# Hardware loops on every engine replaced by Python-unrolled loops in the cross-attention and FFN kernel

A Trainium2 kernel in raw Bass, reviewed for correctness before it was run.

## The reference

~~~python
import numpy as np
import jax
import jax.numpy as jnp
def _softmax(x, axis=-1):
    return jax.nn.softmax(x, axis=axis)
def _gelu(x):
    return jax.nn.gelu(x, approximate=True)
def _silu(x):
    return jax.nn.silu(x)
def _sigmoid(x):
    return jax.nn.sigmoid(x)
def _layernorm(x, axis=-1, eps=1e-05):
    m = jnp.mean(x, axis=axis, keepdims=True)
    v = jnp.var(x, axis=axis, keepdims=True)
    return (x - m) / jnp.sqrt(v + eps)
def _scatter_add(tgt, idx, src, axis=0):
    return tgt.at[idx].add(src)
def _segment_sum(src, seg, n):
    return jax.ops.segment_sum(src, seg, n)
kernel_name = 'mk_xattn_ffn_d1_seqx_r4_9cdcb7'
def setup_inputs(seed: int=0):
    np.random.seed(seed)
    _w = jnp.asarray
    def _rec_inputs():
        import jax
        import jax.numpy as jnp
        _rk = jax.random.key(seed)
        x = -0.0003929 + 0.9999 * jax.random.normal(jax.random.fold_in(_rk, 1), (16, 128, 1024), jnp.float32)
        _lenS = 128 - jax.random.randint(jax.random.fold_in(_rk, 7), (16,), 0, max(1, 128 // 4) + 1, jnp.int32)
        _lenS2 = 128 - jax.random.randint(jax.random.fold_in(_rk, 8), (16,), 0, max(1, 128 // 4) + 1, jnp.int32)
        _ctx_4096P = jax.random.normal(jax.random.fold_in(_rk, 11), (16, 16, 1024), jnp.float32)
        _ctx_4096c = jax.random.dirichlet(jax.random.fold_in(_rk, 511), 0.3 * jnp.ones((16,), jnp.float32), (16, 128))
        _ctx_4096t = jnp.einsum('bsk,bkd->bsd', _ctx_4096c, _ctx_4096P)
        _ctx_4096t = _ctx_4096t * jax.lax.rsqrt(jnp.mean(jnp.square(_ctx_4096t)) + 1e-12) * 0.953939
        ctx_4096 = 2.81802e-05 + 1.00001 * (_ctx_4096t + 0.3 * jax.random.normal(jax.random.fold_in(_rk, 611), (16, 128, 1024), jnp.float32))
        return (x, ctx_4096)
    x, ctx_4096 = _rec_inputs()
    def _L0_xattn_setup():
        import jax, jax.numpy as jnp
        import numpy as np
        EMB_DIM = 128
        HEADS = 8
        key = jax.random.key(seed)
        kq, kk, kv = jax.random.split(key, 3)
        B, C, N = (8, EMB_DIM, 1024)
        q = jax.random.normal(kq, (B, C, N), dtype=jnp.float32)
        k = jax.random.normal(kk, (B, C, N), dtype=jnp.float32)
        v = jax.random.normal(kv, (B, C, N), dtype=jnp.float32)
        return {'q': q, 'k': k, 'v': v}
    _L0_xattn_all = _L0_xattn_setup()
    _L0_xattn_in = {k: v for k, v in _L0_xattn_all.items() if k in ()}
    del _L0_xattn_all
    def _L0_ffn_setup():
        import jax, jax.numpy as jnp
        import numpy as np
        NF4 = jnp.array([-1.0, -0.6961928009986877, -0.5250730514526367, -0.39491748809814453, -0.28444138169288635, -0.18477343022823334, -0.09105003625154495, 0.0, 0.07958029955625534, 0.16093020141124725, 0.24611230194568634, 0.33791524171829224, 0.44070982933044434, 0.5626170039176941, 0.7229568362236023, 1.0], dtype=jnp.float32)
        BLOCK = 64
        def dequant_nf4(codes, scales):
            out_dim, in_dim = codes.shape
            vals = NF4[codes].reshape(out_dim, in_dim // BLOCK, BLOCK)
            return (vals * scales[:, :, None]).reshape(out_dim, in_dim)
        key = jax.random.key(seed)
        ks = jax.random.split(key, 7)
        H, I = (1024, 2752)
        B, S = (4, 512)
        return {'x': jax.random.normal(ks[0], (B, S, H), dtype=jnp.float32), 'gate_codes': jax.random.randint(ks[1], (I, H), 0, 16, dtype=jnp.int32), 'gate_scales': jax.random.uniform(ks[2], (I, H // BLOCK), dtype=jnp.float32) * 0.02, 'up_codes': jax.random.randint(ks[3], (I, H), 0, 16, dtype=jnp.int32), 'up_scales': jax.random.uniform(ks[4], (I, H // BLOCK), dtype=jnp.float32) * 0.02, 'down_codes': jax.random.randint(ks[5], (H, I), 0, 16, dtype=jnp.int32), 'down_scales': jax.random.uniform(ks[6], (H, I // BLOCK), dtype=jnp.float32) * 0.02}
    _L0_ffn_all = _L0_ffn_setup()
    _L0_ffn_in = {k: v for k, v in _L0_ffn_all.items() if k in ('gate_codes', 'gate_scales', 'up_codes', 'up_scales', 'down_codes', 'down_scales')}
    del _L0_ffn_all
    return {'x': x, 'ctx_4096': ctx_4096, 'L0_ffn_gate_codes': _L0_ffn_in['gate_codes'], 'L0_ffn_gate_scales': _L0_ffn_in['gate_scales'], 'L0_ffn_up_codes': _L0_ffn_in['up_codes'], 'L0_ffn_up_scales': _L0_ffn_in['up_scales'], 'L0_ffn_down_codes': _L0_ffn_in['down_codes'], 'L0_ffn_down_scales': _L0_ffn_in['down_scales']}
def reference(x, ctx_4096, L0_ffn_gate_codes, L0_ffn_gate_scales, L0_ffn_up_codes, L0_ffn_up_scales, L0_ffn_down_codes, L0_ffn_down_scales):
    import jax
    import jax.numpy as jnp
    def _L0_xattn_ref(q, k, v):
        import jax, jax.numpy as jnp
        import numpy as np
        EMB_DIM = 128
        HEADS = 8
        B, C, N = q.shape
        H = HEADS
        dh = C // H
        qh = q.transpose(0, 2, 1).reshape(B, N, H, dh)
        kh = k.transpose(0, 2, 1).reshape(B, N, H, dh)
        vh = v.transpose(0, 2, 1).reshape(B, N, H, dh)
        qh = jax.nn.softmax(qh, axis=3)
        kh = jax.nn.softmax(kh, axis=1)
        kvs = jnp.einsum('bnhd,bnhe->bhde', kh, vh)
        out = jnp.einsum('bnhd,bhde->bnhe', qh, kvs)
        return out.transpose(0, 2, 3, 1).reshape(B, C, N)
    def _L0_ffn_ref(x, gate_codes, gate_scales, up_codes, up_scales, down_codes, down_scales):
        import jax, jax.numpy as jnp
        import numpy as np
        NF4 = jnp.array([-1.0, -0.6961928009986877, -0.5250730514526367, -0.39491748809814453, -0.28444138169288635, -0.18477343022823334, -0.09105003625154495, 0.0, 0.07958029955625534, 0.16093020141124725, 0.24611230194568634, 0.33791524171829224, 0.44070982933044434, 0.5626170039176941, 0.7229568362236023, 1.0], dtype=jnp.float32)
        BLOCK = 64
        def dequant_nf4(codes, scales):
            out_dim, in_dim = codes.shape
            vals = NF4[codes].reshape(out_dim, in_dim // BLOCK, BLOCK)
            return (vals * scales[:, :, None]).reshape(out_dim, in_dim)
        Wg = dequant_nf4(gate_codes, gate_scales)
        Wu = dequant_nf4(up_codes, up_scales)
        Wd = dequant_nf4(down_codes, down_scales)
        gate = jnp.einsum('bsh,ih->bsi', x, Wg)
        up = jnp.einsum('bsh,ih->bsi', x, Wu)
        inter = jax.nn.silu(gate) * up
        return jnp.einsum('bsi,hi->bsh', inter, Wd)
    x = x + _L0_xattn_ref(_layernorm(x, axis=-1), ctx_4096, ctx_4096)
    x = x + _L0_ffn_ref(_layernorm(x, axis=-1), L0_ffn_gate_codes, L0_ffn_gate_scales, L0_ffn_up_codes, L0_ffn_up_scales, L0_ffn_down_codes, L0_ffn_down_scales)
    return x
_drawn_inputs = setup_inputs
def setup_inputs(seed=0):
    import zlib
    import numpy as np
    out = dict(_drawn_inputs(seed))
    spreads = {}
    factors = {'L0_ffn_gate_scales': 8.0, 'L0_ffn_up_scales': 8.0, 'L0_ffn_down_scales': 8.0}
    for name, (base, spread) in spreads.items():
        noise = np.random.default_rng([zlib.crc32(name.encode()), seed]).standard_normal(out[name].shape)
        drawn = base * np.exp(spread * noise) if base else spread * noise
        out[name] = jnp.asarray(drawn.astype(out[name].dtype))
    for name, factor in factors.items():
        out[name] = (out[name] * factor).astype(out[name].dtype)
    return out
~~~

## The kernel before

This version passed the check below.

Parts that the change does not touch are left out, as marked.

~~~python
from contextlib import ExitStack
import concourse.bass as bass
from concourse import mybir
F32 = mybir.dt.float32
F32R = mybir.dt.float32r
I32 = mybir.dt.int32
BF16 = mybir.dt.bfloat16
ALU = mybir.AluOpType
ACT = mybir.ActivationFunctionType
AX = mybir.AxisListType
P = 128
HEADS = 8
BLOCK = 64
EPS = 1e-5
WIDE = 512
XS = 4
LR = 4
LINES = [(0.30380716919898987, 1.1266502141952515), (0.1301555633544922, 0.12570476531982422),
         (0.09966795146465302, 0.014562471769750118), (0.09105003625154495, 0.0),
         (0.08134990185499191, -0.0017696022987365723), (0.09180294722318649, -0.02929653413593769),
         (0.12190717458724976, -0.16882604360580444), (0.2770431637763977, -1.2163453102111816)]
CENTRE = 7.0
# ... lines 23 to 43 left out
def xattn_ffn(nc, x, ctx, gu_codes, gu_scales, d_codes, d_scales, out):
    B, C, N = x.shape
    T = B * C
    GU = gu_codes.shape[0]
    KT = d_codes.shape[0]
    HT = N // P
    TB = T // WIDE
    TT = T // P
    HALF = P // 2
    QT = WIDE // P
    FULL = KT - 1
    ITEM = HT * P
    assert C == P and ITEM == N and GU == 2 * FULL + 1 and N == 2 * WIDE and T == TB * WIDE
    assert QT == XS and B % XS == 0 and B >= 2 * XS and FULL % 2 == 1 and TB == 4
    NI = GU + KT
    x1_dram = nc.dram_tensor("x1_scratch", (B, P, N), F32).ap()
    wd_dram = nc.dram_tensor("wd_scratch", (KT, P, N), F32).ap()
    inter_dram = nc.dram_tensor("inter_scratch", (TT, P, KT, P), F32).ap()
    with ExitStack() as st:
        def sb(name, shape, dt):
            return st.enter_context(nc.sbuf_tensor(name, shape, dt))
        def sem(name):
            return st.enter_context(nc.semaphore(name))
        with nc.sbuf_tensor("early1", [P, 2 * HT * T], F32) as early1, nc.sbuf_tensor("early2", [P, 8 * ITEM], F32) as early2:
# ... lines 68 to 70 left out
        F = sb("F", [P, 15 * N], F32)
# ... lines 72 to 93 left out
        banks = [st.enter_context(nc.psum_tensor(f"bank{i}", [P, 2, WIDE], F32)) for i in range(4)]
# ... lines 95 to 114 left out
        SLICES = B // XS
        SL = N // SLICES
# ... lines 117 to 123 left out
        HW = KT * WIDE
        IT = KT * P
        wdh, wdl = [R1[:, 0:2 * HW].rearrange("p (k q n) -> p k q n", k=KT, q=2)[:, :, q] for q in range(2)]
        WB = 2 * HT * WIDE // (2 * WIDE)
        ih = [R2[:, 0:IT], R1[:, 2 * HW:2 * HW + IT]]
        il = [R1[:, 2 * HW + IT:2 * HW + 2 * IT], R1[:, 2 * HW + 2 * IT:2 * HW + 3 * IT]]
        FS = 15
# ... lines 131 to 139 left out
        GROUPS = [(0, 4), (4, 8), (8, 12), (12, FS), (FS, FS + 2), (FS + 2, FS + 4), (FS + 4, FS + 6), (FS + 6, KT)]
# ... lines 141 to 161 left out
        w_ready, wh_ready, wl_ready = sem("w_ready"), sem("wh_ready"), sem("wl_ready")
        wd_stored = [sem(f"wd_stored{s}") for s in range(2)]
        gate_done, up_done, silu_ready = sem("gate_done"), sem("up_done"), sem("silu_ready")
        blocks_done = sem("blocks_done")
        up_copied = sem("up_copied")
        inter_stored = [sem(f"inter_stored{s}") for s in range(2)]
        stage_in = [sem(f"stage_in{g}") for g in range(len(GROUPS))]
        wdh_ready, wdl_ready = sem("wdh_ready"), sem("wdl_ready")
        inter_in = [sem(f"inter_in{s}") for s in range(2)]
        late_in = [sem(f"late_in{s}") for s in range(2)]
        x1_in = [sem(f"x1_in{s}") for s in range(2)]
        ih_ready, il_ready = sem("ih_ready"), sem("il_ready")
        ih_first, il_first = sem("ih_first"), sem("il_first")
        down_step, y_ready = sem("down_step"), sem("y_ready")
        y_stored = [sem(f"y_stored{s}") for s in range(2)]
        dve_step = sem("dve_step")
        pool_step = sem("pool_step")
        NCONST = 3
        LOOPS = B // XS - 1
        PAIRS = FULL // 2
        TILES = 2 * TT
        def batch(p, k, d):
            if isinstance(p, int) and not 0 <= p * XS + k - d < B:
                return None
            return Batch(p, k - d)
        def mixer(engine, turn, stages):
            for k in range(XS):
                turn(0, k)
            with engine.Fori(0, LOOPS) as p:
                for k in range(XS, 2 * XS):
                    turn(p, k)
            for k in range(XS, XS + stages - 1):
                turn(LOOPS, k)
        def tokens_of(v, b):
            cols = slice(b.xslot * P, (b.xslot + 1) * P)
            if isinstance(b.n, int):
                return v[:, b.xround, :, cols]
            return v[:, bass.ds(b.xround, 1), :, cols].rearrange("p o t n -> p (o t) n")
        def slice_at(p, k):
            g = p + k // XS
            return (None if isinstance(g, int) and g >= SLICES else g), k % XS
        def columns(v, g):
            return v[:, :, g * SL:(g + 1) * SL] if isinstance(g, int) else v[:, :, bass.ds(g * SL, SL)]
        block = st.enter_context(nc.Block())
        @block.sync
        def _(sp):
            def load_codes(slot, src):
                sp.dma_start(codes[slot], src).then_inc(codes_in[slot], 16)
            def load_scales(slot, src):
                for h in range(2):
                    sp.dma_start(scales[slot][h * BLOCK:(h + 1) * BLOCK, :],
                                 src[h:h + 1, :].to_broadcast([BLOCK, ITEM])).then_inc(scales_in[slot], 16)
            def at(a, i):
                return a[i] if isinstance(i, int) else a[bass.ds(i, 1)].rearrange("o p n -> (o p) n")
            def load_item(n, slot, cod, scl, i):
                wait(sp, code7_ready, n - 1)
                load_codes(slot, at(cod, i))
# ... lines 219 to 232 left out
                    load_ctx(b)
                if old:
                    sp.dma_start(at(x1_dram, old.n), x1[old.slot]).then_inc(x1_free[old.slot], 16)
            load_x(Batch(0, 0))
            load_ctx(Batch(0, 0))
            sp.dma_start(fcodes, gu_codes[0:2].rearrange("i p n -> p i n")).then_inc(fcodes_in, 16)
            load_x(Batch(0, 1))
            load_ctx(Batch(0, 1))
            for i in range(2):
                for h in range(2):
                    sp.dma_start(fscales[h * BLOCK:(h + 1) * BLOCK, i, :],
                                 gu_scales[i][h:h + 1, :].to_broadcast([BLOCK, ITEM])).then_inc(fscales_in, 16)
            mixer(sp, mixer_turn, XS)
            load_codes(0, d_codes[0])
            sp.wait_ge(ctx_turned, B)
            sp.wait_ge(expk_ready, B)
            load_codes(1, gu_codes[2])
            sp.wait_ge(x1_free[0], 16 + B // 2 * 16)
            sp.wait_ge(x2_ready, B - 1)
            load_scales(0, d_scales[0])
            mixer_turn(LOOPS, 2 * XS - 1)
            sp.wait_ge(x1_free[1], 16 + B // 2 * 16)
            sp.wait_ge(x2_ready, B)
            load_scales(1, gu_scales[2])
            def store_block(c, tb, rows=None):
                s = tb % 2
                sp.wait_ge(blocks_done, c * TB + tb + 1 + TB)
                if rows is None:
                    dst = inter_dram[tb * QT:(tb + 1) * QT, :, bass.ds(c, 1), :].rearrange("q p o n -> p (q o) n")
                    sp.dma_start(dst, inter[s].rearrange("p (q n) -> p q n", q=QT)).then_inc(inter_stored[s], 16)
                    return
                for a in range(2):
                    dst = inter_dram[tb * QT:(tb + 1) * QT, a * HALF:(a + 1) * HALF, c, :].rearrange("q p n -> p q n")
                    sp.dma_start(dst, inter[s][0:HALF, :].rearrange("p (q n) -> p q n", q=QT)).then_inc(inter_stored[s], 16)
            def store_wd(c, par):
                sp.wait_ge(w_ready, c * 3 + 3)
                sp.dma_start(at(wd_dram, c), w[par]).then_inc(wd_stored[par], 16)
            with sp.Fori(0, PAIRS) as p:
                for j in range(2):
                    c = p * 2 + j
                    n = p * 6 + 2 + 3 * j
                    load_item(n + 2, j, gu_codes, gu_scales, c * 2 + 3)
                    store_wd(c, j)
                    store_block(c, 0)
                    load_item(n + 3, 1 - j, d_codes, d_scales, c + 1)
                    store_block(c, 1)
                    load_item(n + 4, j, gu_codes, gu_scales, c * 2 + 4)
                    store_block(c, 2)
                    store_block(c, 3)
            def load_stage(half, g):
                a, b = GROUPS[g]
                src = wd_dram[a:b, :, half * WIDE:(half + 1) * WIDE].rearrange("k p n -> p k n")
                if a < FS:
                    dst = F[:, a * WIDE:b * WIDE].rearrange("p (k n) -> p k n", n=WIDE)
                else:
                    r = rest[a - FS]
                    dst = R2[:, r:r + (b - a) * WIDE].bitcast(F32).rearrange("p (k n) -> p k n", n=WIDE)
                sp.dma_start(dst, src).then_inc(stage_in[g], 16)
            def load_tile(t, slot, half, cols=(0, KT)):
                g = t + half * TT
                wait(sp, il_ready, g - 1)
                a, b = cols
                dst = it[slot][:, a * P:b * P].rearrange("p (k n) -> p k n", n=P)
                src = inter_dram[t] if isinstance(t, int) else \
                    inter_dram[bass.ds(t, 1)].rearrange("o p k n -> (o p) k n")
                sp.dma_start(dst, src[:, a:b, :]).then_inc(inter_in[slot], 16)
            c = FULL - 1
            load_item(NI - 1, 0, d_codes, d_scales, KT - 1)
# ... lines 301 to 327 left out
            sp.wait_ge(gate_done, TB * KT)
            load_stage(0, 7)
            for s in range(2):
                sp.wait_ge(inter_stored[s], 16 * (2 * FULL + 4))
            for t in range(2):
                sp.dma_start(it[t][:, FS * P:].rearrange("p (k n) -> p k n", n=P),
                             inter_dram[t, :, FS:, :]).then_inc(late_in[t], 16)
            def load_x1(t, slot, half):
                sp.dma_start(xo[slot], at(x1_dram, t)[:, half * WIDE:(half + 1) * WIDE]).then_inc(x1_in[slot], 16)
            def store_y(t, slot, half):
                sp.wait_ge(y_ready, t + half * TT + 1)
                sp.dma_start(at(out, t)[:, half * WIDE:(half + 1) * WIDE], yo[slot]).then_inc(y_stored[slot], 16)
            def tile_pair(q, half):
                for s in range(2):
                    t = q * 2 + s
                    load_tile(t, s, half)
                    store_y(t - 2, s, half)
                    load_x1(t, s, half)
            for half in range(2):
                for t in range(2):
                    if half:
                        load_tile(t, t, half)
                        store_y(TT - 2 + t, t, half - 1)
                    load_x1(t, t, half)
                tile_pair(1, half)
                if half == 0:
                    for g in range(len(GROUPS)):
                        load_stage(1, g)
                with sp.Fori(2, TT // 2) as q:
                    tile_pair(q, half)
            for s in range(2):
                store_y(TT - 2 + s, s, 1)
            for s in range(2):
                sp.wait_ge(y_stored[s], 16 * TT)
        @block.gpsimd
        def _(pool):
            own = Steps(pool_step)
            m = [own.mark(nc.gpsimd.memset(a, v)) for a, v in
                 ((ident[:, :], 0.0), (headmask[:, :], 1.0), (headsel[:, :], 1.0), (halfneg[:, :], -0.5), (one[:, :], 1.0), (eps[:, :], EPS))]
            pool.wait_ge(pool_step, m[-1])
            nc.gpsimd.affine_select(out=ident[:, :], in_=ident[:, :], compare_op=ALU.not_equal, fill=1.0, base=0,
                                    pattern=[[-1, P]], channel_multiplier=1).then_inc(consts_ready, 1)
            D = P // HEADS
            for a, cols in ((headmask[:, :].rearrange("p (h d) -> p h d", h=HEADS), D), (headsel[:, :].unsqueeze(2), 1)):
                k = own.mark(nc.gpsimd.affine_select(out=a, in_=a, compare_op=ALU.is_ge, fill=0.0, base=0,
                                                     pattern=[[-D, HEADS], [0, cols]], channel_multiplier=1))
                pool.wait_ge(pool_step, k)
                nc.gpsimd.affine_select(out=a, in_=a, compare_op=ALU.is_ge, fill=0.0, base=D - 1,
                                        pattern=[[D, HEADS], [0, cols]], channel_multiplier=-1).then_inc(consts_ready, 1)
            def inverse_root(mv_ready, n, dst, mid, src, mid_ready, ready):
                pool.wait_ge(mv_ready, n + 1)
                nc.gpsimd.tensor_tensor(mid, src, eps[:, :], ALU.add).then_inc(mid_ready, 1)
                pool.wait_ge(mid_ready, n + 1)
                nc.gpsimd.tensor_tensor(dst, mid, halfneg[:, :], ALU.pow).then_inc(ready, 1)
            def mixer_turn(p, k):
                a, b, c = batch(p, k, 0), batch(p, k, 3), batch(p, k, 1)
                g, j = slice_at(p, k)
# ... lines 385 to 423 left out
        def _(act):
# ... lines 425 to 464 left out
                if c:
                    act.wait_ge(nmr2_ready, c.n + 1)
                    nc.scalar.activation(x2, x1[c.slot], ACT.Identity, bias=nmr2[:, :], scale=rstd2[:, :]).then_inc(x2_ready, 1)
            mixer(act, mixer_turn, 2)
            def silu_of(c, tb):
                act.wait_ge(gate_done, c * TB + tb + 1)
                act.wait_ge(blocks_done, c * TB + tb - 1 + TB)
                nc.scalar.activation(silu[tb % 2], banks[tb][:, 0, :], ACT.Silu).then_inc(silu_ready, 1)
            def chunk_pair(p, first=0):
                for j in range(2):
                    c = p * 2 + j
                    n = p * 6 + 2 + 3 * j
                    if j >= first:
                        lines_of(act, n, j)
                    silu_of(c, 0)
                    lines_of(act, n + 1, 1 - j)
                    silu_of(c, 1)
                    lines_of(act, n + 2, j, lambda: hi_of(n + 1, 1 - j, c + 1, 0, 1 - j))
                    hi_of(n + 2, j, c + 1, 1, 1 - j)
                    silu_of(c, 2)
                    silu_of(c, 3)
            def last_turns():
                mixer_turn(LOOPS, XS + 1)
                mixer_turn(LOOPS, XS + 2)
            act.wait_ge(kv_done, B)
            act.wait_ge(rden_turned, B)
            lines_of(act, 2, 0, last_turns)
            chunk_pair(0, 1)
            with act.Fori(1, PAIRS) as p:
                chunk_pair(p)
            c = FULL - 1
            lines_of(act, NI - 3, 0)
            silu_of(c, 0)
            lines_of(act, NI - 2, 1)
            hi_of(NI - 2, 1, FULL, 0, 1)
            silu_of(c, 1)
            lines_of(act, NI - 1, 0)
            silu_of(c, 2)
            silu_of(c, 3)
            def last_block(tb):
                s = tb % 2
                act.wait_ge(gate_done, FULL * TB + tb + 1)
                act.wait_ge(blocks_done, FULL * TB + tb - 1 + TB)
                nc.scalar.activation(silu[s][0:HALF, :], banks[tb][0:HALF, 0, :], ACT.Silu).then_inc(silu_ready, 1)
                act.wait_ge(inter_stored[s], 16 * (2 * FULL + 2 * (tb // 2)))
                nc.scalar.copy(inter[s][0:HALF, :], banks[tb][HALF:P, 0, :]).then_inc(up_copied, 1)
            def split_weights(half, a=0, b=KT):
                for k in range(a, b):
                    for g, (start, _) in enumerate(GROUPS):
                        if start == k:
                            act.wait_ge(stage_in[g], 16 * (half + 1))
                    if half:
                        act.wait_ge(down_step, KT * (TT - 1) + k + 1)
                    nc.scalar.copy(wdh[:, k, :], stage[k]).then_inc(wdh_ready, 1)
            def split_tile(g, slot, uses):
                act.wait_ge(inter_in[slot], uses)
                wait(act, down_step, (g - 1) * KT)
                nc.scalar.copy(ih[slot], it[slot]).then_inc(ih_ready, 1)
            last_block(0)
            split_weights(0, 0, WB // 2)
            last_block(1)
            split_weights(0, WB // 2, WB + WB // 2)
            last_block(2)
            act.wait_ge(inter_in[0], 16)
            act.wait_ge(up_done, FULL * TB)
            nc.scalar.copy(ih[0][:, 0:FS * P], it[0][:, 0:FS * P]).then_inc(ih_first, 1)
            last_block(3)
            split_weights(0, WB + WB // 2, FS)
            act.wait_ge(inter_in[1], 16)
            nc.scalar.copy(ih[1][:, 0:FS * P], it[1][:, 0:FS * P]).then_inc(ih_first, 1)
            split_weights(0, FS, KT)
            for t in range(2):
                act.wait_ge(late_in[t], 16)
                nc.scalar.copy(ih[t][:, FS * P:], it[t][:, FS * P:]).then_inc(ih_ready, 1)
            for half in range(2):
                g0, u0 = half * TT, 16 * half * TT // 2
                if half:
                    split_tile(g0, 0, u0 + 16)
                    split_weights(half)
                    split_tile(g0 + 1, 1, u0 + 16)
                with act.Fori(0, TT // 2 - 1) as q:
                    for s in range(2):
                        split_tile(q * 2 + (g0 + 2 + s), s, q * 16 + (u0 + 32))
        @block.vector
        def _(dve):
            own = Steps(dve_step)
            def after(token):
                dve.wait_ge(dve_step, token)
            for i in range(TB):
                nc.vector.memset(credit[:, i:i + 1], 0.0).then_inc(blocks_done, 1)
            for s in range(2):
                nc.vector.memset(credit[:, TB + s:TB + s + 1], 0.0).then_inc(x1_free[s], 16)
            def centre(s, uses):
                dve.wait_ge(codes_in[s], uses)
                nc.vector.tensor_scalar(code7[s], codes[s], CENTRE, None, ALU.subtract).then_inc(code7_ready, 1)
            def merge(n, s, uses, middle=None, w_free=None):
                at = lambda q: lines[q % LR]
                vt = nc.vector
                dve.wait_ge(line_ready, n * 8 + 2)
                vt.scalar_tensor_tensor(low, at(0), 0.0, at(1), ALU.min, ALU.min).then_inc(lines_merged, 1)
                for q in (2, 3):
                    dve.wait_ge(line_ready, n * 8 + q + 1)
                    dve.wait_ge(lines_merged, n * 6 + q - 1)
                    vt.tensor_tensor(low, low, at(q), ALU.min).then_inc(lines_merged, 1)
                if middle:
                    middle()
                dve.wait_ge(line_ready, n * 8 + 6)
                vt.tensor_tensor(high, at(4), at(5), ALU.max).then_inc(lines_merged, 1)
                for q in (6, 7):
# ... lines 574 to 593 left out
            def fmerge(g, j, i):
                if g is None or j not in (1, 2):
                    return
                dst, op = (flow, ALU.min) if j == 1 else (fhigh, ALU.max)
                dve.wait_ge(fline_ready, g * 8 + (j - 1) * LR + i + 2)
                if i == 0:
                    wait(dve, fsum_ready, g)
                    m = nc.vector.scalar_tensor_tensor(dst, flines[0], 0.0, flines[1], op, op)
                else:
                    dve.wait_ge(fmerged, g * 6 + (j - 1) * 3 + i)
                    m = nc.vector.tensor_tensor(dst, dst, flines[i + 1], op)
                m.then_inc(fmerged, 1)
            def mixer_turn(p, k):
# ... lines 607 to 651 left out
                wait(dve, inter_stored[tb % 2], c * 32 + 16 * (tb // 2))
                nc.vector.tensor_tensor(inter[tb % 2], silu[tb % 2], banks[tb][:, 1, :], ALU.mult).then_inc(blocks_done, 1)
            centre(0, 32)
            mixer_turn(LOOPS, XS + 2)
            def chunk_pair(p):
                for j in range(2):
                    c = p * 2 + j
                    n = p * 6 + 2 + 3 * j
                    def uses(i):
                        return p * 48 + 16 * ((2 + 3 * j + i) // 2 + 1)
                    def after_low():
                        if isinstance(n, int) and n == 2:
                            mixer_turn(LOOPS, XS + 3)
                        centre(1 - j, uses(1))
                    def after_low_3():
                        dve.wait_ge(w_ready, n + 2)
                        lo_of(c * 2 + 2, 1 - j, 0, 1 - j)
                        centre(1 - j, uses(3))
                    merge(n, j, uses(0), after_low)
                    block_out(c, 0)
                    merge(n + 1, 1 - j, uses(1), lambda: centre(j, uses(2)))
                    block_out(c, 1)
                    merge(n + 2, j, uses(2), after_low_3, (wd_stored[j], p * 16 + 16))
                    dve.wait_ge(w_ready, n + 3)
                    lo_of(c * 2 + 3, j, 1, 1 - j)
                    block_out(c, 2)
                    block_out(c, 3)
            chunk_pair(0)
            with dve.Fori(1, PAIRS) as p:
                own.enter(p, 6, first=1)
                chunk_pair(p)
            own.leave(PAIRS)
            c = FULL - 1
            def loads(n):
                return 16 * (n // 2 + 1)
            merge(NI - 3, 0, loads(NI - 3), lambda: centre(1, loads(NI - 2)))
            block_out(c, 0)
            merge(NI - 2, 1, loads(NI - 2), lambda: centre(0, loads(NI - 1)))
            dve.wait_ge(w_ready, NI - 1)
            lo_of(2 * FULL, 1, 0, 1)
            block_out(c, 1)
            merge(NI - 1, 0, loads(NI - 1), None, (wd_stored[0], 16 * (FULL // 2 + 1)))
            block_out(c, 2)
            block_out(c, 3)
            def last_block(tb):
                s = tb % 2
                dve.wait_ge(silu_ready, FULL * TB + tb + 1)
                dve.wait_ge(up_copied, tb + 1)
                nc.vector.tensor_tensor(inter[s][0:HALF, :], inter[s][0:HALF, :], silu[s][0:HALF, :], ALU.mult).then_inc(blocks_done, 1)
            def split_weights(half, a=0, b=KT):
                for k in range(a, b):
                    dve.wait_ge(wdh_ready, half * KT + k + 1)
                    nc.vector.tensor_tensor(wdl[:, k, :], stage[k], wdh[:, k, :].bitcast(F32), ALU.subtract).then_inc(wdl_ready, 1)
            def lo_of_tile(slot, a=0, b=FULL):
                cols = slice(a * P, b * P)
                return nc.vector.tensor_tensor(il[slot][:, cols], it[slot][:, cols], ih[slot].bitcast(F32)[:, cols], ALU.subtract)
            def lo_last(slot):
# ... lines 709 to 714 left out
                lo_last(slot)
            def tile_out(g, slot, uses):
                dve.wait_ge(down_step, (g + 1) * KT)
                dve.wait_ge(x1_in[slot], uses)
                wait(dve, y_stored[slot], uses - 16)
                nc.vector.tensor_tensor(yo[slot], xo[slot], banks[slot][:, 0, :], ALU.add).then_inc(y_ready, 1)
            for tb, (a, b) in enumerate(((0, WB // 2), (WB // 2, WB + WB // 2), (0, 0), (WB + WB // 2, FS))):
                last_block(tb)
                split_weights(0, a, b)
            for t in range(2):
                dve.wait_ge(ih_first, t + 1)
                lo_of_tile(t, 0, FS).then_inc(il_first, 1)
            split_weights(0, FS, KT)
            for half in range(2):
                g0 = half * TT
                if half:
                    split_tile(g0, 0)
                    split_weights(half)
                    tile_out(g0 - 1, 1, 16 * (TT // 2))
                    split_tile(g0 + 1, 1)
                else:
                    for t in range(2):
                        dve.wait_ge(ih_ready, t + 1)
                        lo_of_tile(t, FS)
                        lo_last(t)
                tile_out(g0, 0, 16 * (half * TT // 2 + 1))
                split_tile(g0 + 2, 0)
                tile_out(g0 + 1, 1, 16 * (half * TT // 2 + 1))
                with dve.Fori(0, TT // 2 - 2) as q:
                    for s in range(2):
                        g = q * 2 + (g0 + 3 + s)
                        split_tile(g, 1 - s)
                        tile_out(g - 1, s, q * 16 + 16 * (half * TT // 2 + 2))
                split_tile(g0 + TT - 1, 1)
                tile_out(g0 + TT - 2, 0, 16 * (half + 1) * TT // 2)
            tile_out(TILES - 1, 1, 16 * TT)
        @block.tensor
        def _(pe):
            def turn_tiles(dst, src):
                for t in range(HT):
                    i = pe.transpose(dst[:, t * P:(t + 1) * P], src[:, t * P:(t + 1) * P], ident[:, :])
                return i
            def mixer_turn(p, k):
                a, b, c = [batch(p, k, i) for i in range(3)]
                if a:
                    pe.wait_ge(ctx_in[a.slot], (a.round + 1) * 16)
                    wait(pe, expkT_ready, a.n)
                    turn_tiles(pCtxT, cs[a.slot]).then_inc(ctx_turned, 1)
                if b:
                    pe.wait_ge(rdenw_ready, b.n + 1)
                    wait(pe, x1_ready, b.n)
                    turn_tiles(pRdenT, rdenw).then_inc(rden_turned, 1)
                if a:
                    pe.wait_ge(expq_ready, a.n + 1)
                    wait(pe, rden_ready, a.n)
                    for t in range(HT):
                        i = pe.matmul(pDen[:, t * HEADS:(t + 1) * HEADS], expq[a.slot][:, t * P:(t + 1) * P], headsel[:, :],
# ... lines 772 to 795 left out
            mixer(pe, mixer_turn, 2)
            def products(dst, par, g, tb):
                for t in range(HT):
                    hi, lo = (wgu[:, par, q, g, t * P:(t + 1) * P] for q in range(2))
                    pe.matmul(dst, hi, xh[:, tb, t, :], start=(t == 0), stop=False)
                    pe.matmul(dst, hi, xl[:, tb, t, :], start=False, stop=False)
                    i = pe.matmul(dst, lo, xh[:, tb, t, :], start=False, stop=(t == HT - 1))
                return i
            def gate(c, par, tb):
                pe.wait_ge(blocks_done, c * TB + tb + 1)
                if tb == 0:
                    pe.wait_ge(wl_ready, c * 2 + 1)
                products(banks[tb][:, 0, :], par, 0, tb).then_inc(gate_done, 1)
            def up(c, par, tb):
                if tb == 0:
                    pe.wait_ge(wl_ready, c * 2 + 2)
                products(banks[tb][:, 1, :], par, 1, tb).then_inc(up_done, 1)
            def chunk(c, par, first=0):
                for tb in range(first, TB):
                    gate(c, par, tb)
                    up(c, par, tb)
            pe.wait_ge(xl_ready, QT)
            pe.wait_ge(expkT_ready, B)
            pe.wait_ge(fwl_ready, SLICES)
            gate(0, 0, 0)
            mixer_turn(LOOPS, XS + 1)
            up(0, 0, 0)
            pe.wait_ge(rden_ready, B)
            pe.wait_ge(kvs_ready, B)
            pe.wait_ge(x1_ready, B)
            pe.wait_ge(xl_ready, B)
            chunk(0, 0, 1)
            with pe.Fori(0, PAIRS) as p:
                for j in range(2):
                    chunk(p * 2 + (1 + j), 1 - j)
            for tb in range(TB):
                pe.wait_ge(blocks_done, FULL * TB + tb + 1)
                pe.wait_ge(wl_ready, GU)
                products(banks[tb][:, 0, :], 1, 0, tb).then_inc(gate_done, 1)
            def tile(g, slot, half, first=False, k0=0):
                pe.wait_ge(il_ready, g + 1)
                wait(pe, y_ready, g - 1)
                dst = banks[slot][:, 0, :]
                for k in range(k0, KT):
                    if first:
                        pe.wait_ge(wdl_ready, half * KT + k + 1)
                    h, l = (v[slot][:, k * P:(k + 1) * P] for v in (ih, il))
                    if k < FULL:
                        pe.matmul(dst, h, wdh[:, k, :], start=(k == 0), stop=False)
                        pe.matmul(dst, h, wdl[:, k, :], start=False, stop=False)
                        i = pe.matmul(dst, l, wdh[:, k, :], start=False, stop=False)
                    else:
                        pe.matmul(dst, h, wdh[:, k, :], start=False, stop=False)
                        i = pe.matmul(dst, h, wdl[:, k, :], start=False, stop=True)
                    i.then_inc(down_step, k0 + 1 if k == k0 else 1)
            def first_part(t):
                dst, h, l = banks[t][:, 0, :], ih[t], il[t]
                pe.wait_ge(blocks_done, FULL * TB + TB + t + 1)
                pe.wait_ge(ih_first, t + 1)
                for k in range(FS):
                    if t == 0:
                        pe.wait_ge(wdl_ready, k + 1)
                    pe.matmul(dst, h[:, k * P:(k + 1) * P], wdh[:, k, :], start=(k == 0), stop=False)
                    pe.matmul(dst, h[:, k * P:(k + 1) * P], wdl[:, k, :], start=False, stop=False)
                pe.wait_ge(il_first, t + 1)
                for k in range(FS):
                    pe.matmul(dst, l[:, k * P:(k + 1) * P], wdh[:, k, :], start=False, stop=False)
            for t in range(2):
                first_part(t)
            for t in range(2):
                tile(t, t, 0, t == 0, FS)
            for half in range(2):
                g0 = half * TT
                if half:
                    tile(g0, 0, half, True)
                    tile(g0 + 1, 1, half)
                with pe.Fori(0, TT // 2 - 1) as q:
                    for s in range(2):
                        tile(q * 2 + (g0 + 2 + s), s, half)
def kernel(x, ctx_4096, L0_ffn_gate_codes, L0_ffn_gate_scales, L0_ffn_up_codes, L0_ffn_up_scales,
           L0_ffn_down_codes, L0_ffn_down_scales):
    import numpy as np
    import concourse.bacc as bacc
    from concourse.bass_utils import run_bass_kernel_spmd as run
    x, ctx = np.ascontiguousarray(x), np.ascontiguousarray(ctx_4096)
    I, H = L0_ffn_gate_codes.shape
    full, half = I // P, I % P
    def turned(codes, scales, a, b):
        c = np.asarray(codes)[a:b].T.reshape(H // P, P, b - a).transpose(1, 0, 2)
        s = np.asarray(scales)[a:b].T.reshape(H // P, 2, b - a).transpose(1, 0, 2)
        return c, s
    gu_c, gu_s = [], []
    for c in range(full):
        for codes, scales in ((L0_ffn_gate_codes, L0_ffn_gate_scales), (L0_ffn_up_codes, L0_ffn_up_scales)):
            a, b = turned(codes, scales, c * P, (c + 1) * P)
            gu_c.append(a.reshape(P, H))
            gu_s.append(b.reshape(2, H))
    g, u = (turned(codes, scales, full * P, I) for codes, scales in
            ((L0_ffn_gate_codes, L0_ffn_gate_scales), (L0_ffn_up_codes, L0_ffn_up_scales)))
    gu_c.append(np.concatenate([g[0], u[0]], axis=2).reshape(P, H))
    gu_s.append(np.concatenate([g[1], u[1]], axis=2).reshape(2, H))
    dc, ds = np.asarray(L0_ffn_down_codes).T, np.asarray(L0_ffn_down_scales).T
    d_c = np.concatenate([dc, dc[full * P:]]).reshape(full + 1, P, H)
    d_s = np.concatenate([ds, ds[2 * full:]]).reshape(full + 1, 2, H)
    arrays = {"x": x, "ctx": ctx, "gu_codes": np.stack(gu_c), "gu_scales": np.stack(gu_s),
              "d_codes": d_c, "d_scales": d_s}
    nc = bacc.Bacc("TRN2", target_bir_lowering=False, num_devices=1, dynamic_dma_scratch_size=1024)
    args, ins = [], {}
    for name, a in arrays.items():
        ins[f"in_{name}"] = np.ascontiguousarray(a)
        args.append(nc.dram_tensor(f"in_{name}", a.shape, mybir.dt.from_np(a.dtype), kind="ExternalInput").ap())
    out = nc.dram_tensor("out_y", x.shape, F32, kind="ExternalOutput").ap()
# ... lines 908 to 911 left out
~~~

## The change

The change replaces the run-time `Fori` loops of the sync, scalar, vector and tensor programs, and of the shared `mixer` helper, with plain Python `range` loops. Every trip is then emitted with constant addresses and constant semaphore thresholds, which removes branches and register arithmetic. `store_block` indexes `inter_dram` by the integer chunk instead of a one-wide dynamic slice. The order of work and all synchronisation are meant to stay as they were.

~~~diff
--- before.py
+++ after.py
@@ -186,9 +186,9 @@
             return Batch(p, k - d)
         def mixer(engine, turn, stages):
             for k in range(XS):
                 turn(0, k)
-            with engine.Fori(0, LOOPS) as p:
+            for p in range(0, LOOPS):
                 for k in range(XS, 2 * XS):
                     turn(p, k)
             for k in range(XS, XS + stages - 1):
                 turn(LOOPS, k)
@@ -257,18 +257,18 @@
             def store_block(c, tb, rows=None):
                 s = tb % 2
                 sp.wait_ge(blocks_done, c * TB + tb + 1 + TB)
                 if rows is None:
-                    dst = inter_dram[tb * QT:(tb + 1) * QT, :, bass.ds(c, 1), :].rearrange("q p o n -> p (q o) n")
+                    dst = inter_dram[tb * QT:(tb + 1) * QT, :, c, :].rearrange("q p n -> p q n")
                     sp.dma_start(dst, inter[s].rearrange("p (q n) -> p q n", q=QT)).then_inc(inter_stored[s], 16)
                     return
                 for a in range(2):
                     dst = inter_dram[tb * QT:(tb + 1) * QT, a * HALF:(a + 1) * HALF, c, :].rearrange("q p n -> p q n")
                     sp.dma_start(dst, inter[s][0:HALF, :].rearrange("p (q n) -> p q n", q=QT)).then_inc(inter_stored[s], 16)
             def store_wd(c, par):
                 sp.wait_ge(w_ready, c * 3 + 3)
                 sp.dma_start(at(wd_dram, c), w[par]).then_inc(wd_stored[par], 16)
-            with sp.Fori(0, PAIRS) as p:
+            for p in range(0, PAIRS):
                 for j in range(2):
                     c = p * 2 + j
                     n = p * 6 + 2 + 3 * j
                     load_item(n + 2, j, gu_codes, gu_scales, c * 2 + 3)
@@ -352,9 +352,9 @@
                 tile_pair(1, half)
                 if half == 0:
                     for g in range(len(GROUPS)):
                         load_stage(1, g)
-                with sp.Fori(2, TT // 2) as q:
+                for q in range(2, TT // 2):
                     tile_pair(q, half)
             for s in range(2):
                 store_y(TT - 2 + s, s, 1)
             for s in range(2):
@@ -489,9 +489,9 @@
             act.wait_ge(kv_done, B)
             act.wait_ge(rden_turned, B)
             lines_of(act, 2, 0, last_turns)
             chunk_pair(0, 1)
-            with act.Fori(1, PAIRS) as p:
+            for p in range(1, PAIRS):
                 chunk_pair(p)
             c = FULL - 1
             lines_of(act, NI - 3, 0)
             silu_of(c, 0)
@@ -541,9 +541,9 @@
                 if half:
                     split_tile(g0, 0, u0 + 16)
                     split_weights(half)
                     split_tile(g0 + 1, 1, u0 + 16)
-                with act.Fori(0, TT // 2 - 1) as q:
+                for q in range(0, TT // 2 - 1):
                     for s in range(2):
                         split_tile(q * 2 + (g0 + 2 + s), s, q * 16 + (u0 + 32))
         @block.vector
         def _(dve):
@@ -676,9 +676,9 @@
                     lo_of(c * 2 + 3, j, 1, 1 - j)
                     block_out(c, 2)
                     block_out(c, 3)
             chunk_pair(0)
-            with dve.Fori(1, PAIRS) as p:
+            for p in range(1, PAIRS):
                 own.enter(p, 6, first=1)
                 chunk_pair(p)
             own.leave(PAIRS)
             c = FULL - 1
@@ -739,9 +739,9 @@
                         lo_last(t)
                 tile_out(g0, 0, 16 * (half * TT // 2 + 1))
                 split_tile(g0 + 2, 0)
                 tile_out(g0 + 1, 1, 16 * (half * TT // 2 + 1))
-                with dve.Fori(0, TT // 2 - 2) as q:
+                for q in range(0, TT // 2 - 2):
                     for s in range(2):
                         g = q * 2 + (g0 + 3 + s)
                         split_tile(g, 1 - s)
                         tile_out(g - 1, s, q * 16 + 16 * (half * TT // 2 + 2))
@@ -824,9 +824,9 @@
             pe.wait_ge(kvs_ready, B)
             pe.wait_ge(x1_ready, B)
             pe.wait_ge(xl_ready, B)
             chunk(0, 0, 1)
-            with pe.Fori(0, PAIRS) as p:
+            for p in range(0, PAIRS):
                 for j in range(2):
                     chunk(p * 2 + (1 + j), 1 - j)
             for tb in range(TB):
                 pe.wait_ge(blocks_done, FULL * TB + tb + 1)
@@ -868,9 +868,9 @@
                 g0 = half * TT
                 if half:
                     tile(g0, 0, half, True)
                     tile(g0 + 1, 1, half)
-                with pe.Fori(0, TT // 2 - 1) as q:
+                for q in range(0, TT // 2 - 1):
                     for s in range(2):
                         tile(q * 2 + (g0 + 2 + s), s, half)
 def kernel(x, ctx_4096, L0_ffn_gate_codes, L0_ffn_gate_scales, L0_ffn_up_codes, L0_ffn_up_scales,
            L0_ffn_down_codes, L0_ffn_down_scales):
~~~

## The check

The check is the build for the chip, then a run in the instruction-level simulator with its race detector on. The run must end, and the outputs must be finite and agree with the reference within bounds. The ways it can end:

A. it passes
B. a data race: two accesses to the same memory (SBUF, PSUM or DRAM) that nothing orders, a PSUM bank conflict among them
C. a semaphore race: a wait that different increments can meet, or an increment or clear that is not ordered with a wait and can change what the wait sees
D. deadlock or hang: instructions wait on each other for ever, whether the build finds the cycle, the simulator stops, or the run times out
E. NaN or inf turns up in an output or on the way
F. wrong values: finite, but they differ from the reference by more than the check allows
G. a read of memory that was never written or still holds another tile's data, or an access out of bounds
H. the build refuses the kernel: no space, an operand or instruction that the hardware rules do not allow, or a check of the builder such as low-precision accumulation
I. the chip stops the program with an error

## The review, before the run

Sizes: B=16, XS=4, LOOPS=3, FULL=21, KT=22, GU=43, NI=65, PAIRS=10, TT=16. Unrolling keeps each engine's instruction order, so the risk lies in helpers that treat an int differently from a loop variable, or that expect to be traced once per loop.

**`Steps` on the vector engine (least trusted).** `own.enter(p, 6, first=1)` now runs nine times, for p=1..9, where it was traced once.
- The class is not shown, but its job follows from its use. The `6` fits one mark per `merge`, with six merges per pair. `first=1` makes the offset `(p - first) * 6` relative to the marks already counted. `own.leave(PAIRS)` restores a plain count afterwards.
- Under `Fori`, the Python count stands still while p supplies the trips. Unrolled, `mark` has already counted the earlier trips when `enter` adds the offset.
- Let N be the count after `chunk_pair(0)`. Trip p=1 gives tokens N+1 to N+6, which is right. On trip p=2 the count is already N+6 and the offset is 6, so the first token is N+13. `dve_step` reaches only N+7 at that mark.
- `after(token)` is `dve.wait_ge(dve_step, token)`, and the vector engine is the one that raises `dve_step`. It would then wait on its own future.
- The other engines would follow. `w_ready` and `blocks_done` stop, so sync stops on one of them and the tensor engine stops in `gate`.
- The wait cannot be treated as spare: the Trainium skill's VectorE page says the per-op drain does not make a same-engine read-after-write safe.
- This is harmless only if `enter` keeps the base of its first call or ignores integers. Code written for a single traced call has little reason to do either.

**Mixer.** Unrolled p=0..2 with k=4..7 gives turn indices 4..15.
- With delays 0 to 4, `batch` stays in 0..15, so its `None` branch is not newly taken.
- `slice_at` gives g=1..3, below SLICES=4.
- `tokens_of` and `columns` have integer branches.
- If the hidden vector `mixer_turn` also enters `Steps`, or tests `isinstance(p, int)` to recognise prologue or tail, the same fault would appear earlier.

**`store_block`.** `inter_dram[..., :, c, :]` is [4,128,128], rearranged to [128,4,128]. That matches `inter[s]` viewed with q=4, and the half-chunk branch already uses this form. Each call adds 16 to `inter_stored[s]`, two per slot per chunk, which agrees with `c * 32 + 16 * (tb // 2)`. Safe.

**Loads.** For c=0..19, `gu_codes` indices reach 2*19+4=42 and `d_codes` indices reach 20. Both are in range, and `at` handles ints. Safe.

**Weight buffer `w`.** `(wd_stored[j], p * 16 + 16)` asks for p+1 stores on that parity, and the `store_wd` for that chunk is issued earlier. Unchanged.

**FFN PSUM.** `gate` waits `blocks_done >= c*TB+tb+1`, with four initial credits. The tensor engine runs chunk 0 and then chunks 1 to 20. Unchanged.

**Down phase.** Sync trips q=2..7 cover tiles 4..15. Scalar and tensor trips q=0..6 cover g0+2..g0+15. Vector trips q=0..5 split g0+3..g0+14, and g0+15 follows. `y_stored` thresholds step by 16 per slot. Unchanged.

**Special cases.** `isinstance(n, int) and n == 2` still holds only for the first chunk, because unrolled n starts at 8.

**Numerics, layout and space.** No arithmetic, dtype or allocation changes. The program is longer, but the executed instructions are nearly the same.

If `Steps` is not safe under repeated entry, its tokens most naturally come out too high, which hangs the run. An internal assertion would instead stop the build, and tokens that came out too low would give a race.

Chances: A 0.27, B 0.03, C 0.02, D 0.59, E 0.01, F 0.02, G 0.01, H 0.04, I 0.01.

Forecast: D.

## The result

The version deadlocked.

~~~text
DeadlockException: Deadlock detected!
simulate(): machine quiescent with 9 timeline(s) still parked — deadlock:
  core 0 I-13435: parked on SemWait { wait: SyncWait { sync_type: semaphore, id: 96, ant_name: Some("barrier_Pool_Activation_PE_DVE_SP_gather"), wait_mode: sem_ge_imm, wait_value: Some(4), wait_reg: None }, receive_overhead_ns: 8 }
  core 0 I-1775: parked on SemWait { wait: SyncWait { sync_type: semaphore, id: 153, ant_name: Some("lines_merged"), wait_mode: sem_ge_imm, wait_value: Some(91), wait_reg: None }, receive_overhead_ns: 8 }
  core 0 I-1777: parked on DeviceAcquire { device: Engine { engine: Activation, component: WAIT_STAGE }, role: OTHER, parts: DeviceParts { mask: 65535, mode: 0 } }
  core 0 I-1779: parked on DeviceAcquire { device: Engine { engine: Activation, component: WAIT_STAGE }, role: OTHER, parts: DeviceParts { mask: 65535, mode: 0 } }
  core 0 I-1781: parked on DeviceAcquire { device: Engine { engine: Activation, component: WAIT_STAGE }, role: OTHER, parts: DeviceParts { mask: 65535, mode: 0 } }
  core 0 I-1783: parked on DeviceAcquire { device: Engine { engine: Activation, component: WAIT_STAGE }, role: OTHER, parts: DeviceParts { mask: 65535, mode: 0 } }
  core 0 I-264: parked on SemWait { wait: SyncWait { sync_type: semaphore, id: 154, ant_name: Some("w_ready"), wait_mode: sem_ge_imm, wait_value: Some(15), wait_reg: None }, receive_overhead_ns: 0 }
  core 0 I-4074: parked on SemWait { wait: SyncWait { sync_type: semaphore, id: 190, ant_name: Some("dve_step"), wait_mode: sem_ge_imm, wait_value: Some(19), wait_reg: None }, receive_overhead_ns: 11 }
  core 0 I-7958: parked on SemWait { wait: SyncWait { sync_type: semaphore, id: 162, ant_name: Some("blocks_done"), wait_mode: sem_ge_imm, wait_value: Some(21), wait_reg: None }, receive_overhead_ns: 12 }
  Core 0: DVE waits for an instruction of its own.
  Core 0: DVE is stuck at I-4074 (EventSemaphore, just before kernel.py:582): dve_step (Sem190) is 13 and must be >= 19. DVE I-4099 (TensorScalarPtr, kernel.py:580) would add 1, but comes 15 instructions after this wait, on the same engine; 49 more instructions would add to it.
  Core 0: PE is stuck at I-7958 (EventSemaphore, just before kernel.py:800): blocks_done (Sem162) is 20 and must be >= 21. DVE I-4079 (TensorTensor, kernel.py:653) would add 1, but comes 3 instructions after I-4074, where DVE is stuck; 71 more instructions would add to it.
[cut]
~~~

## Why

**The fault.** In the vector program the diff turns `with dve.Fori(1, PAIRS) as p:` into `for p in range(1, PAIRS):` and keeps `own.enter(p, 6, first=1)` in the body. Under `Fori` that body was traced once, with p as the trip variable. Under `range` it is traced nine times, and `own.mark` counts the marks of every trip by itself. The trip offset is then added to a count that already holds the earlier trips.

**Arithmetic.** The body of `Steps` is left out, but the tool's counts pin the sizes.
- Merges run from n=2 to n=64, which is 63. The tool reports `dve_step` at 13, one add at I-4099 and "49 more instructions". That is 13 + 50 = 63, so there is one mark per merge and none before the first merge.
- Thirteen marks are six from `chunk_pair(0)`, six from trip p=1 and one from the first merge of trip p=2.
- The right token at that point is 13. The wait asks for 19, which is 6 too many. An offset of (p - first) * 6 gives 0 at p=1 and 6 at p=2, so the first unrolled trip passes and the second stops.

**The place.** `blocks_done` is 20: four credits and the sixteen blocks of chunks 0 to 3. The next add, I-4079 at line 653, is `block_out(4, 0)`, and it comes three instructions after I-4074. So I-4074 lies in merge n=14, the first of trip p=2.

**Order and cycle.** On the vector engine the order is the mark of merge 14 (done), the wait I-4074, `block_out(4, 0)` with I-4079, and then the next mark, I-4099, "15 instructions after this wait, on the same engine". The waiter stands ahead of the instructions that would release it: "DVE waits for an instruction of its own."

**The others follow.**
- The tensor engine is in `gate` for c=5, tb=0 and needs 5*4+0+1 = 21. That is I-4079, behind I-4074.
- The wait for `w_ready` 15 is sync's in `load_item` for n+2 = 16, just ahead of `store_wd` with c=4, which asks for the same 4*3+3 = 15. The lines that raise `w_ready` are left out.
- The wait for `lines_merged` 91 = 15*6+1 needs the first operation of merge n=15, also behind I-4074. The four parks on the Activation engine's WAIT_STAGE sit with it.
- The barrier wait fits Pool having finished, though the tool does not name its engine.

**Repair (not run).** No repair is shown. The smallest one that needs no knowledge of `Steps` restores `with dve.Fori(1, PAIRS) as p:` around `own.enter` and `chunk_pair(p)`, and leaves the other loops unrolled. `enter` is then traced once again, as in the version that passed. To keep the loop unrolled, delete both `own.enter(p, 6, first=1)` and `own.leave(PAIRS)`, so that `mark` alone counts (not run). That form rests on neither call having another effect. On the reading above, either one should correct the thresholds. Dropping the waits would remove this hang but lose the ordering they give.

**Not involved in this stop.** No message shown points to the new `dst` in `store_block` or to the loops on the other engines as a cause. The vector engine's down-phase loop, which has no `own.enter`, was not reached.

**Not settled.** The exact formula in `enter` is unknown, because any rule that gives 0 and then 6 fits. What `leave` would do after nine calls is also open. No run shows the unrolled down phase, so a second fault there is not excluded.

## On a chip

It should hang on the chip too: the PSUM page of the Trainium skill states that the VectorE queue is strict FIFO, so a wait for 19 cannot be met by increments queued behind it. The skill's page on debugging hangs lists unsatisfiable semaphore waits as a cause of kernel hangs; the run itself shows only the simulator.

## The review in hindsight

The review was right, in letter and in place. The deciding step was to write out the tokens trip by trip: "Trip p=1 gives tokens N+1 to N+6, which is right. On trip p=2 the count is already N+6 and the offset is 6, so the first token is N+13. `dve_step` reaches only N+7 at that mark." With N=6 these are the reported 19 and 13.

It inferred the job of the unseen `Steps` from the arguments `6` and `first=1` and from six merges per pair. It then asked what a call meant for one tracing does when it is traced nine times. Its prediction that sync stops on `w_ready` or `blocks_done` and the tensor engine in `gate` also came out, with c=4 and c=5.

The doubt it left, that `enter` might keep its first base or ignore integers, could not be closed from the printed lines. Its side suspicion that the mixer might show the fault earlier did not come true: the mark counts leave no room for marks made before the first merge.

## What to carry to other kernels

When a hardware loop becomes a Python loop, look for helpers that keep a count while the code is traced and take the loop variable as a correction. Traced once, the correction supplies the trips; traced every trip, it can count them twice. Work out the thresholds for at least the first two unrolled trips, because an offset of (p - first) times a step is zero on the first. On an in-order engine, a wait on a semaphore that the engine alone raises must ask for no more than what stands before it in program order.
